# A change to a kernel

A Trainium2 kernel in raw Bass. Each change is traced through the code before it is run; then its result is given, and at the end why.

## The inputs

The reference program's inputs, by name, type and shape:

~~~text
L0_attn_x: float32 [8, 512, 128]
L0_attn_Wq: float32 [128, 128]
L0_attn_bq: float32 [128]
L0_attn_Wk: float32 [128, 128]
L0_attn_bk: float32 [128]
L0_attn_Wv: float32 [128, 128]
L0_attn_bv: float32 [128]
L0_attn_Wo: float32 [128, 128]
L0_attn_bo: float32 [128]
L0_ffn_g1: float32 [128]
L0_ffn_be1: float32 [128]
L0_ffn_mix_w: float32 [128, 128]
L0_ffn_mix_b: float32 [128]
L0_ffn_g2: float32 [128]
L0_ffn_be2: float32 [128]
L0_ffn_router_w: float32 [128, 8]
L0_ffn_w1: float32 [8, 128, 512]
L0_ffn_b1: float32 [8, 512]
L0_ffn_w2: float32 [8, 512, 128]
L0_ffn_b2: float32 [8, 128]
L0_c: float32 [8, 128]
L0_wmod: float32 [128, 768]
L1_attn_phase: float32 [4, 128]
L1_attn_Wq: float32 [128, 512]
L1_attn_bq: float32 [512]
L1_attn_Wk: float32 [128, 512]
L1_attn_bk: float32 [512]
L1_attn_Wv: float32 [128, 512]
L1_attn_bv: float32 [512]
L1_attn_Wo: float32 [512, 128]
L1_attn_bo: float32 [128]
L1_ffn_Wqkv: float32 [6, 128, 3072]
L1_ffn_q_scale: float32 [6, 64]
L1_ffn_k_scale: float32 [6, 64]
L1_ffn_Wo: float32 [6, 1024, 128]
L1_ffn_ln_g: float32 [6, 128]
L1_ffn_ln_b: float32 [6, 128]
L1_ffn_W1: float32 [6, 128, 682]
L1_ffn_b1: float32 [6, 682]
L1_ffn_W2: float32 [6, 341, 128]
L1_ffn_b2: float32 [6, 128]
L1_c: float32 [8, 128]
L1_wmod: float32 [128, 768]
~~~

## The kernel

This version passes the check below. Parts that the changes do not touch are left out, as marked.

~~~python
from contextlib import ExitStack
import numpy as np
import concourse.bass as bass
from concourse import mybir
F32 = mybir.dt.float32
BF16 = mybir.dt.bfloat16
ACT = mybir.ActivationFunctionType
ALU = mybir.AluOpType
AX_X = mybir.AxisListType.X
B, T, D = 8, 512, 128
P = 128
TT = T // P
EPS = 1e-5
BANK = 512
NEG = -1e30
H0, HD0 = 16, 8
# ... lines 17 to 19 left out
INNER = H2 * HD2
QK_SCALE = 8.0
DI = 341
PADW = WIN + 1
# ... lines 24 to 31 left out
    half = HD0 // 2
# ... lines 33 to 42 left out
    pick = np.zeros((P, H0, P), f)
# ... lines 44 to 62 left out
    scale = (base[None, :] ** power[:, None]).astype(f)
    scale = np.concatenate([scale, scale], 1)
# ... lines 65 to 73 left out
def across(v, n=P):
# ... lines 75 to 77 left out
        self.nc, self.ctx = nc, ctx
    def sb(self, ctx, name, shape, dt=F32):
        return ctx.enter_context(self.nc.sbuf_tensor(name, shape, dt))
    def ps(self, ctx, name, shape, dt=F32):
# ... lines 82 to 84 left out
def prelude(core, A, C):
# ... lines 86 to 92 left out
    S = core
    with ExitStack() as ctx:
# ... lines 95 to 108 left out
        with nc.Block() as block:
            @block.sync
            def _(sp):
                for g in range(4):
                    sp.dma_start(xt[:, 8 * g:8 * g + 8, :],
                                 A["L0_attn_x"].rearrange("b t d -> (b t) d")[1024 * g:1024 * g + 1024, :]
                                 .rearrange("(n p) d -> p n d", p=P)).then_inc(loaded, 16)
                for n, ap in (("L0_attn_bk", S.bq[:, 1:2]), ("L0_attn_bq", S.bq[:, 0:1]), ("L0_attn_bo", S.bo0[:, :])):
                    sp.dma_start(ap, column(A[n])).then_inc(small, 16)
                sp.dma_start(S.bv0[:, :], across(A["L0_attn_bv"])).then_inc(small, 16)
                sp.wait_ge(loaded, 64)
                sp.wait_ge(small, 16 * NSMALL)
            @block.gpsimd
            def _(pool):
                pool.dma_start(S.pick[:, :, :].rearrange("p h m -> p (h m)"), C["pick"]).then_inc(cast, 16)
                pool.dma_start(S.identb[:, :], C["ident"]).then_inc(cast, 16)
                pool.memset(S.xa[:, :, 0:PADW], 0.0)
                pool.memset(S.xb[:, :, 0:PADW], 0.0)
                pool.wait_ge(cast, 32)
            @block.tensor
            def _(pe):
# ... lines 130 to 142 left out
                for l in range(2):
                    for j in range(6):
                        at = (l * 6 + j) * B
                        mm = pe.matmul(pm[:, 1, at:at + B], wmod[:, l, P * j:P * j + P], sct[:, l, :],
# ... lines 147 to 198 left out
def norm_stage(core, source, target, scale, shift, batches=B):
    nc, S = core.nc, core
# ... lines 201 to 204 left out
    def stage(before):
        with ExitStack() as ctx:
# ... lines 207 to 209 left out
            with nc.Block() as block:
# ... lines 211 to 225 left out
                def _(act):
                    act.preload_act_table_set("natural_log_exp_and_others")
                    for r in range(batches // U):
# ... lines 229 to 234 left out
                        for u in range(U):
# ... lines 236 to 239 left out
                            act.activation(work[:, u, :], work[:, u, :], ACT.Exp, scale=-0.5).then_inc(rstd_ready, 1)
                @block.vector
                def _(dve):
                    for b in range(batches):
                        u = b % U
                        dve.wait_ge(rstd_ready, before + b + 1)
                        dve.tensor_tensor(work[:, u, :], pc[:, u, :], work[:, u, :], ALU.mult).then_inc(scaled, 1)
                        dve.wait_ge(scaled, before + b + 1)
                        dve.tensor_scalar(target(b), work[:, u, :], scale(b), shift(b), ALU.mult, ALU.add).then_inc(done, 1)
# ... lines 249 to 266 stand in the diff
        mb = core.sb(ctx, "a0_maxparts", [96, T], BF16)
        pt = core.sb(ctx, "a0_probs", [P, 4, T])
        os_ = core.sb(ctx, "a0_o", [P, 2, T])
        rc = core.sb(ctx, "a0_rsum", [P, TT, GH])
        on = core.sb(ctx, "a0_onorm", [P, TT, P])
        of = core.sb(ctx, "a0_of", [P, T])
        tx = core.sb(ctx, "a0_tx", [P, T])
        ring = core.ps(ctx, "a0_ring", [P, 4, BANK])
        og = core.ps(ctx, "a0_og", [P, 2, BANK])
# ... lines 276 to 405 stand in the diff
                    dve.wait_ge(sm["part_step"], k + 1)
                    dve.tensor_tensor(rem[:, 0, :], t2[0:H0, :], mb[0:H0, :], ALU.subtract).then_inc(sm["part_step"], 1)
                    dve.wait_ge(sm["part_step"], k + 2)
                    dve.tensor_copy(mid[:, :], rem[:, 0, :]).then_inc(sm["part_step"], 1)
                    dve.wait_ge(sm["part_step"], k + 3)
                    dve.tensor_copy(mb[32:32 + H0, :], mid[:, :]).then_inc(sm["part_step"], 1)
# ... lines 412 to 417 stand in the diff
                        dve.reciprocal(rc[:, :, :], t[:, :, :, HD0]).then_inc(sm["onorm_step"], 1)
                        dve.wait_ge(sm["onorm_step"], b * 8 + 2 * g + 2)
                        o = on[:, :, GH * HD0 * g:GH * HD0 * (g + 1)].rearrange("p c (j d) -> p c j d", j=GH)
                        dve.tensor_tensor(o, t[:, :, :, 0:HD0], rc[:, :, :].unsqueeze(3).broadcast_to([P, TT, GH, HD0]),
                                          ALU.mult).then_inc(sm["onorm_step"], 1)
                    dve.wait_ge(sm["y_done"], b + 1)
                    dve.tensor_scalar(tx[:, :], t2[:, :], S.bo0[:, 0:1], S.mod[:, 0, 2, bass.ds(b, 1)], ALU.add,
# ... lines 425 to 430 stand in the diff
    with ExitStack() as ctx:
        w = core.sb(ctx, "mix_w", [P, P])
        bias = core.sb(ctx, "mix_b", [P, 1])
        tmp = core.sb(ctx, "mix_tmp", [P, 4, T])
        pm = core.ps(ctx, "mix_ps", [P, 4, BANK])
        with nc.Block() as block:
            @block.sync
            def _(sp):
                sp.dma_start(w[:, :], A["L0_ffn_mix_w"]).then_inc(loaded, 16)
                sp.dma_start(bias[:, :], column(A["L0_ffn_mix_b"])).then_inc(loaded, 16)
            @block.tensor
            def _(pe):
                pe.wait_ge(loaded, 32)
                for b in range(B):
                    if b >= 4:
                        pe.wait_ge(step, b - 3)
                    pe.matmul(pm[:, b % 4, :], w[:, :], S.xa[:, b, PADW:], start=True, stop=True).then_inc(mixed, 1)
            @block.vector
            def _(dve):
                dve.wait_ge(loaded, 32)
                for b in range(B):
                    dve.wait_ge(mixed, b + 1)
                    dve.scalar_tensor_tensor(out=tmp[:, b % 4, :], in0=pm[:, b % 4, :], scalar=bias[:, 0:1],
                                             in1=S.xa[:, b, PADW:], op0=ALU.add, op1=ALU.add).then_inc(step, 1)
                    dve.wait_ge(step, b + 1)
                    dve.tensor_tensor(S.h[:, b, :], S.h[:, b, :], tmp[:, b % 4, :], ALU.add).then_inc(done, 1)
def router_stage(core, A, comb, b1t, b2t):
    nc, S = core.nc, core
    loaded = core.sem("rt_loaded")
    logits, biases, step = core.sem("rt_logits"), core.sem("rt_biases"), core.sem("rt_step")
    exp_done, turned, taken = core.sem("rt_exp"), core.sem("rt_turned"), core.sem("rt_taken")
    zeroed = core.sem("rt_zeroed")
    N = B * TT
    with ExitStack() as ctx:
# ... lines 465 to 469 left out
        mx, sm = core.sb(ctx, "rt_max", [P, N]), core.sb(ctx, "rt_sum", [P, N])
# ... lines 471 to 473 left out
        parts = core.sb(ctx, "rt_parts", [P, N, 96])
        pl = core.ps(ctx, "rt_pl", [P, BANK])
        pb = core.ps(ctx, "rt_pb", [P, BANK])
        pt = core.ps(ctx, "rt_pt", [P, 4, BANK])
        with nc.Block() as block:
            @block.sync
            def _(sp):
                sp.dma_start(w[:, :], A["L0_ffn_router_w"]).then_inc(loaded, 16)
                sp.dma_start(b1[:, :], A["L0_ffn_b1"].rearrange("e (c p) -> (e c) p", p=P)).then_inc(loaded, 16)
                sp.dma_start(b2[:, :], A["L0_ffn_b2"]).then_inc(loaded, 16)
                sp.dma_start(low[:, :], A["lower"]).then_inc(loaded, 16)
            @block.tensor
            def _(pe):
                pe.wait_ge(loaded, 64)
                for n in range(N):
                    b, c = n // TT, n % TT
                    mm = pe.matmul(pl[:, E0 * n:E0 * n + E0], S.xa[:, b, PADW + P * c:PADW + P * c + P], w[:, :],
# ... lines 491 to 502 left out
            def _(act):
                act.preload_act_table_set("natural_log_exp_and_others")
                act.wait_ge(step, 2)
                act.activation(pr[:, :, :], pr[:, :, :], ACT.Exp).then_inc(exp_done, 1)
                for b in range(B):
                    act.wait_ge(turned, b + 1)
                    act.activation(comb[:, b, :], pt[0:96, b % 4, :], ACT.Identity).then_inc(taken, 1)
            @block.gpsimd
            def _(pool):
                pool.memset(parts[:, :, :], 0.0).then_inc(zeroed, 1)
# ... lines 513 to 556 left out
def experts_stage(core, comb, w1, w2, b1t, b2t):
    nc, S = core.nc, core
    FC = F0 // P
    NH = E0 * FC
    sm = {n: core.sem("ex_" + n) for n in "h_done h_ready y_done c_done c_ready y_ready acc_ready x_ready".split()}
    with ExitStack() as ctx:
        hs = core.sb(ctx, "ex_hs", [P, 2 * FC, T])
# ... lines 564 to 567 left out
        py = core.ps(ctx, "ex_py", [P, 2, BANK])
        pc = core.ps(ctx, "ex_pc", [P, 2, BANK])
        with nc.Block() as block:
            @block.tensor
            def _(pe):
                pe.wait_ge(S.experts_loaded, 32)
                with pe.Fori(0, B) as b:
# ... lines 575 to 583 left out
                    def down(e):
                        pe.wait_ge(sm["y_ready"], b * E0 + e + 1)
                        for f in range(FC):
                            n = e * FC + f
                            pe.wait_ge(sm["h_ready"], b * NH + n + 5)
                            mm = pe.matmul(py[:, e % 2, :], w2[:, e, f, :], hs[:, n % (2 * FC), :], start=(f == 0),
# ... lines 590 to 597 left out
            def _(act):
# ... lines 599 to 601 left out
                with act.Fori(0, B) as b:
                    for e in range(E0):
# ... lines 604 to 611 left out
                        act.activation(cs[:, e % 2, :], pc[:, e % 2, :], ACT.Identity).then_inc(sm["c_ready"], 1)
            @block.vector
            def _(dve):
                dve.sem_inc(sm["y_ready"], 2)
                dve.sem_inc(sm["y_done"], 2)
                dve.sem_inc(sm["x_ready"], 1)
                with dve.Fori(0, B) as b:
                    for e in range(E0):
                        dve.wait_ge(sm["y_done"], b * E0 + e + 3)
                        dve.wait_ge(sm["c_ready"], b * E0 + e + 3)
                        dve.wait_ge(sm["acc_ready"], b * E0 + e + 1)
                        dve.scalar_tensor_tensor(out=ys[:, e % 2, :], in0=py[:, e % 2, :], scalar=b2t[:, e:e + 1],
                                                 in1=cs[:, e % 2, :], op0=ALU.add, op1=ALU.mult).then_inc(sm["y_ready"], 1)
                    dve.wait_ge(sm["acc_ready"], b * E0 + E0 + 2)
                    dve.scalar_tensor_tensor(out=S.xr[:, b, :], in0=acc[:, :], scalar=S.mod[:, 0, 5, bass.ds(b, 1)],
                                             in1=S.xr[:, b, :], op0=ALU.mult, op1=ALU.add).then_inc(sm["x_ready"], 1)
            @block.gpsimd
            def _(pool):
                pool.sem_inc(sm["acc_ready"], 2)
                with pool.Fori(0, B) as b:
                    pool.wait_ge(sm["x_ready"], b + 1)
                    for e in range(E0):
                        pool.wait_ge(sm["y_ready"], b * E0 + e + 3)
                        if e:
# ... lines 636 to 642 stand in the diff
        w2 = core.sb(ctx, "moe_w2", [P, E0, F0 // P, P])
        comb = core.sb(ctx, "moe_comb", [96, B, T], BF16)
        b1t, b2t = core.sb(ctx, "moe_b1", [P, 32]), core.sb(ctx, "moe_b2", [P, 8])
        gb = core.sb(ctx, "moe_norms", [P, 4])
        S.experts_loaded, gains = core.sem("experts_loaded"), core.sem("gains_loaded")
        with nc.Block() as block:
            @block.sync
            def _(sp):
                for i, n in enumerate(("g1", "be1", "g2", "be2")):
                    sp.dma_start(gb[:, i:i + 1], column(A["L0_ffn_" + n])).then_inc(gains, 16)
                sp.dma_start(w1[:, :, :], A["L0_ffn_w1"].rearrange("e d f -> d e f")).then_inc(S.experts_loaded, 16)
                sp.dma_start(w2[:, :, :, :], A["L0_ffn_w2"].rearrange("e (c p) d -> p e c d", p=P)).then_inc(S.experts_loaded, 16)
# ... lines 655 to 660 stand in the diff
        router_stage(core, {**A, "lower": C["lower"]}, comb, b1t, b2t)
        experts_stage(core, comb, w1, w2, b1t, b2t)
def attention1(core, A, C):
    nc, S = core.nc, core
    sm = {n: core.sem("a1_" + n) for n in ("loaded loaded_cast trig_step trig_ready sin_done hs_ready proj_done act_ready dve_ready s_done v_done "
                                           "max_ready sub_ready exp_done sum_ready rsum_ready norm_ready t_done t_ready "
                                           "v_ready o_done o_ready y_done gated x_ready start setup").split()}
    NB = T // TB
    NG = NB // 4
    SCALE = float(HD1) ** -0.5
    TWO_PI = 2 * np.pi
    TP_HI = float(np.float32(6.28125))
    TP_LO = float(TWO_PI - 6.28125)
    MAGIC = 1.5 * 2.0 ** 23
    with ExitStack() as ctx:
# ... lines 676 to 687 left out
        hs = core.sb(ctx, "a1_hs", [P, T])
# ... lines 689 to 693 left out
        at = core.sb(ctx, "a1_pt", [P, 2, 4, P])
        mx, su, rs = (core.sb(ctx, "a1_" + n, [P, 2, 4]) for n in ("max", "sum", "rsum"))
        ot = core.sb(ctx, "a1_o", [P, H1, T])
        tx = core.sb(ctx, "a1_tx", [P, T])
        ring = core.ps(ctx, "a1_ring", [P, 4, BANK])
        ps = core.ps(ctx, "a1_s", [P, 2, BANK])
        po = core.ps(ctx, "a1_po", [P, BANK])
        py = core.ps(ctx, "a1_py", [P, BANK])
        with nc.Block() as block:
# ... lines 703 to 722 left out
                    pool.tensor_copy(hs[:, :], S.h[:, b, :]).then_inc(sm["hs_ready"], 1)
# ... lines 724 to 730 left out
            def _(pe):
                pe.wait_ge(sm["loaded"], NLOAD)
                pe.wait_ge(sm["setup"], 1)
                pe.sem_inc(sm["v_done"], 1)
                pe.sem_inc(sm["t_done"], 2)
                with pe.Fori(0, B) as b:
# ... lines 737 to 748 left out
                    def scores(g):
# ... lines 750 to 755 left out
                        for i in range(4):
                            for part in range(2):
                                mm = pe.matmul(ps[:, g % 2, P * i:P * i + P],
# ... lines 759 to 764 left out
                        for h in range(H1):
                            for i in range(4):
                                at_ = TB * (4 * g + i)
                                mm = pe.matmul(ring[TB * h:TB * h + TB, g % 2, P * i:P * i + P], hs[:, at_:at_ + TB],
# ... lines 769 to 777 left out
                    def weighted(g):
# ... lines 779 to 781 left out
                        for i in range(4):
                            mm = pe.matmul(po[:, P * i:P * i + P], vs[:, g % 2, i, :], at[:, g % 2, i, :], start=True, stop=True)
# ... lines 784 to 793 left out
                    for j in range(H1):
                        mm = pe.matmul(py[:, :], wo[:, j, :], ot[:, :, :].rearrange("p h (r j) -> p h r j", j=H1)[:, :, :, j],
# ... lines 796 to 825 left out
                dve.sem_inc(sm["v_ready"], 1)
                dve.sem_inc(sm["sub_ready"], 2)
                dve.sem_inc(sm["o_ready"], 1)
                dve.sem_inc(sm["x_ready"], 1)
# ... lines 830 to 832 left out
                dve.sem_inc(sm["y_done"], 1)
# ... lines 834 to 870 left out
                            dve.tensor_reduce(mx[:, i, :], S4, AX_X, ALU.max).then_inc(sm["max_ready"], 1)
# ... lines 872 to 895 left out
                    dve.tensor_tensor(S.xr[:, b, :], S.xr[:, b, :], tx[:, :], ALU.add).then_inc(sm["x_ready"], 1)
NPAIR = H2 // 2
NT = B * TT
NW = P // WIN
class LocalAttention:
# ... lines 901 to 904 left out
        self.core = core
        self.sm = {n: core.sem("la_" + n) for n in self.NAMES}
        self.xs_ready = [core.sem("la_xs%d_ready" % i) for i in range(TT)]
        sb = lambda name, shape, dt=F32: core.sb(ctx, "la_" + name, shape, dt)
# ... lines 909 to 917 left out
        self.sq, self.t1, self.t2 = (self.work[:, i, :, :] for i in range(3))
# ... lines 919 to 925 left out
        self.mx, self.su, self.rs = (sb(n, [P, 2, NPAIR]) for n in ("max", "sum", "rsum"))
# ... lines 927 to 930 left out
        nc, S, sm = self.core.nc, self.core, self.sm
# ... lines 932 to 934 left out
            def _(sp):
                for i, n in enumerate(("cos2", "sin2")):
                    sp.dma_start(self.rope[:, i, :, :, :].rearrange("p t k d -> p (t k d)"), C[n]).then_inc(loaded, 16)
                sp.wait_ge(loaded, 32)
            @block.gpsimd
            def _(pool):
                pool.dma_start(self.maskf[:, :, :].rearrange("p n m -> p (n m)"), C["mask2"]).then_inc(cast, 16)
                pool.memset(self.qb[:, :, :, :].rearrange("p a b c -> p (a b c)"), 0.0)
                pool.memset(self.pb[:, :, :, :, :, :].rearrange("p a b c d e -> p (a b c d e)"), 0.0)
                pool.memset(self.kt[:, 0, :, 0:WIN], 0.0)
                pool.wait_ge(cast, 16)
            @block.vector
            def _(dve):
                dve.wait_ge(cast, 16)
                dve.tensor_copy(self.mask[:, :, :, :], self.maskf[:, :, :].unsqueeze(2).broadcast_to([P, 2, NPAIR, 2 * WIN])).then_inc(ready, 1)
                for n in ("qkn_ready", "cos_ready", "o_taken", "add_ready"):
                    dve.sem_inc(sm[n], 2)
                for n in ("proj_done", "s_done", "pt_done", "o_done", "y_done", "pt_taken", "x_ready", "sin_ready", "ssmax_ready",
                          "rn_ready", "pn_ready", "v_taken", "turn_done"):
                    dve.sem_inc(sm[n], 4)
    def layer(self, layer, weights_count, src, dst, A):
        nc, S, sm = self.core.nc, self.core, self.sm
# ... lines 957 to 967 left out
        with ExitStack() as ctx:
            pa = S.ps(ctx, "la_pa", [P, 4, BANK])
            ring = S.ps(ctx, "la_ring", [P, 4, BANK])
            with nc.Block() as block:
                @block.tensor
                def _(pe):
                    def project(n, b, i, k):
                        if k == 0:
                            pe.wait_ge(me.xs_ready[i], 32 * (layer * B + b) + 32)
                            pe.wait_ge(sm["x_ready"], G(n) + 1)
                        pe.wait_ge(sm["sin_ready"], 2 * G(n - 1) + k + 1 + 4)
                        for half in range(2):
                            at = INNER * k + BANK * half
                            mm = pe.matmul(pa[:, 2 * k + half, :], me.xs[:, i, WIN:], me.wqkv[:, at:at + BANK], start=True, stop=True)
                        mm.then_inc(sm["proj_done"], 1)
# ... lines 983 to 1204 left out
                def _(dve):
# ... lines 1206 to 1224 left out
                    def rope(n, i, k):
# ... lines 1226 to 1232 left out
                        t2 = me.t2[:, k, :].rearrange("p (h d) -> p h d", h=H2)
# ... lines 1234 to 1248 left out
                        dve.tensor_reduce(me.mx[:, u, :], sc, AX_X, ALU.max).then_inc(sm["max_ready"], 1)
# ... lines 1250 to 1259 left out
                    def add_x(n, b, i):
                        dve.wait_ge(sm["y_done"], G(n) + 1 + 4)
                        at = slice(PADW + P * i, PADW + P * i + P)
                        dve.tensor_tensor(dst[:, b, at], pa[:, 0, 0:P], src[:, b, at], ALU.add).then_inc(sm["x_ready"], 1)
# ... lines 1264 to 1291 left out
def ffn_layer(core, F, layer, src, dst):
    nc, S, sm = core.nc, core, F.sm
    NC = 3
    sizes = [P, P, DI - 2 * P]
    with ExitStack() as ctx:
        pa = core.ps(ctx, "ff_pa", [P, NC, BANK])
        pg = core.ps(ctx, "ff_pg", [P, NC, BANK])
        py = core.ps(ctx, "ff_py", [P, 2, BANK])
        with nc.Block() as block:
# ... lines 1301 to 1307 left out
            def _(pe):
                def one(b, u):
# ... lines 1310 to 1317 left out
                    for c in range(NC):
                        pe.wait_ge(sm["h_ready"], NC * G(b) + c + 4)
                        mm = pe.matmul(py[:, u, :], F.w2[0:sizes[c], c, :], F.hs[0:sizes[c], u, c, :], start=(c == 0),
# ... lines 1321 to 1324 left out
            def _(act):
                def one(b, u):
                    for c in range(NC):
                        act.wait_ge(sm["gate_done"], NC * G(b) + c + 1)
                        act.wait_ge(sm["h_ready"], NC * G(b) + c + 1)
                        act.activation(F.gl[0:sizes[c], c, :], pg[0:sizes[c], c, :], ACT.Gelu,
                                       bias=F.b1[0:sizes[c], 3 + c:4 + c]).then_inc(sm["gelu_ready"], 1)
                act.preload_act_table_set("gelu_and_others")
                loop(act, one)
            @block.vector
            def _(dve):
                def one(b, u):
                    dve.wait_ge(sm["y_done"], G(b) + 1)
                    for c in range(NC):
                        dve.wait_ge(sm["a_done"], NC * G(b) + c + 1)
                        dve.wait_ge(sm["gelu_ready"], NC * G(b) + c + 4)
                        dve.scalar_tensor_tensor(out=F.hs[0:sizes[c], u, c, :], in0=pa[0:sizes[c], c, :],
                                                 scalar=F.b1[0:sizes[c], c:c + 1], in1=F.gl[0:sizes[c], c, :],
                                                 op0=ALU.add, op1=ALU.mult).then_inc(sm["h_ready"], 1)
                    dve.wait_ge(sm["y_done"], G(b) + 3)
                    dve.scalar_tensor_tensor(out=dst[:, b, PADW:], in0=py[:, u, :], scalar=F.b2[:, 0:1],
                                             in1=src[:, b, PADW:], op0=ALU.add, op1=ALU.add).then_inc(sm["x_ready"], 1)
                loop(dve, one)
class FeedForward:
    def __init__(self, core, ctx, work):
        self.sm = {n: core.sem("ff_" + n) for n in "gate_done a_done gelu_ready h_ready y_done x_ready shifted".split()}
        sb = lambda name, shape: core.sb(ctx, "ff_" + name, shape)
# ... lines 1352 to 1354 left out
        self.hs = flat[:, 0:6 * T].rearrange("p (u c t) -> p u c t", u=2, c=3)
        self.gl = flat[:, 6 * T:9 * T].rearrange("p (c t) -> p c t", c=3)
def shift_stage(core, F, layer, src):
    nc, S = core.nc, core
    with nc.Block() as block:
        @block.vector
        def _(dve):
            for b in range(B):
                dve.tensor_copy(S.h[0:64, b, :], src[0:64, b, PADW:])
        @block.scalar
# ... lines 1365 to 1371 stand in the diff
    with ExitStack() as ctx:
        L = LocalAttention(core, ctx)
        F = FeedForward(core, ctx, L.work)
        def load_attention(sp, l):
# ... lines 1376 to 1388 left out
        norm_stage(S, lambda b: S.xr[:, b, :], lambda b: S.xa[:, b, PADW:],
                   lambda b: S.mod[:, 1, 4, b:b + 1], lambda b: S.mod[:, 1, 3, b:b + 1])(5 * B)
        L.setup(A, C)
        norm = norm_stage(core, lambda b: S.h[:, b, :], lambda b: S.h[:, b, :], lambda b: F.lnp[:, 0:1], lambda b: F.lnp[:, 1:2])
        with nc.Block() as block:
            @block.sync
            def _(sp):
                load_attention(sp, 0)
            @block.vector
            def _(dve):
                for n, k in (("gelu_ready", 3), ("h_ready", 3), ("x_ready", 2), ("y_done", 2)):
                    dve.sem_inc(F.sm[n], k)
        with nc.Fori(0, DEPTH) as layer:
            with nc.Block() as block:
                @block.sync
                def _(sp):
                    with nc.allow_non_contiguous_dma("small vectors turned onto the partitions"):
                        load_feedforward(sp, layer)
# ... lines 1407 to 1409 left out
                def _(sp):
                    sp.wait_ge(S.weights_f, 160 * layer + 160)
                    load_attention(sp, (layer + 1) % DEPTH)
# ... lines 1413 to 1415 left out
        with nc.Block() as block:
            @block.sync
            def _(sp):
                sp.wait_ge(S.weights_a, 64 * DEPTH + 64)
            @block.vector
            def _(dve):
# ... lines 1422 to 1428 stand in the diff
        S.xr = S.sb(ctx, "xr", [P, B, T])
        S.h = S.sb(ctx, "h", [P, B, T])
        S.xa = S.sb(ctx, "xa", [P, B, XW])
        S.xb = S.sb(ctx, "xb", [P, B, XW])
        S.ident, S.mean, S.center = (S.sb(ctx, n, [P, P]) for n in ("ident", "mean", "center"))
        S.identb = S.sb(ctx, "identb", [P, P], BF16)
        S.mod = S.sb(ctx, "mod", [P, 2, 6, B])
        S.eps = S.sb(ctx, "eps", [P, 1])
        S.half_range = S.sb(ctx, "half_range", [P, 1])
        l0 = ctx.enter_context(ExitStack())
        S.cos0, S.sin0 = (S.sb(l0, n, [P, T]) for n in ("cos0", "sin0"))
        S.swap0, S.headmask0 = S.sb(l0, "swap0", [P, P]), S.sb(l0, "headmask0", [P, H0])
        S.pick = S.sb(l0, "pick", [P, H0, P], BF16)
        S.bq = S.sb(l0, "bq", [P, 4])
        S.bo0 = S.sb(l0, "bo0", [P, 1])
        S.bv0 = S.sb(l0, "bv0", [P, P])
        S.w0 = S.sb(l0, "w0", [P, 6, P])
        S.norms = 0
        S.norm_sems = [S.sem("norm_" + n) for n in ("centered", "squared", "var", "ln", "rstd", "scaled", "done")]
        S.constants_set = S.sem("constants_set")
        with nc.Block() as block:
            @block.vector
            def _(dve):
                dve.memset(S.eps[:, :], EPS).then_inc(S.constants_set, 1)
# ... lines 1453 to 1468 stand in the diff
    with ExitStack() as ctx:
        px = core.ps(ctx, "out_px", [P, 4, BANK])
        xt = core.sb(ctx, "out_tokens", [P, B, T])
        with nc.Block() as block:
            @block.tensor
            def _(pe):
                for n in range(B):
                    if n >= 4:
                        pe.wait_ge(taken, n - 3)
                    for c in range(TT):
                        tr = pe.transpose(px[:, n % 4, P * c:P * c + P], src[:, n, P * c:P * c + P], S.ident[:, :])
                    tr.then_inc(turned, 1)
            @block.scalar
            def _(act):
                for n in range(B):
                    act.wait_ge(turned, n + 1)
                    act.activation(xt[:, n, :], px[:, n % 4, :], ACT.Identity).then_inc(taken, 1)
            @block.sync
            def _(sp):
                for n in range(B):
                    sp.wait_ge(taken, n + 1)
                    sp.dma_start(out[n].rearrange("(c p) d -> p c d", p=P),
                                 xt[:, n, :].rearrange("p (c d) -> p c d", c=TT)).then_inc(stored, 16)
                sp.wait_ge(stored, 16 * B)
# ... lines 1493 to 1515 left out
~~~

## The check

Each version is built for the chip and then run in the instruction-level simulator with its race detector on. The run must end, and the outputs must be finite and agree with the reference within bounds. A version can fail by a data race, a semaphore race, a deadlock, NaN or inf, wrong values, a read of memory that it has not written, or a refusal by the build. The simulator fills memory that was never written with NaN and refuses most reads of bytes that still belong to an earlier tile. The race detector takes semaphore waits and drains, with what follows from them, as order. Queue order serves between TensorE's matmuls and transposes, except in the row-tile case below; on another engine it does not order a compute instruction's write after an earlier compute instruction's read, whatever the distance. It also counts as data races, when nothing orders them, two engines on one PSUM bank and 32-partition quadrant, reads included; two matmuls from different row tiles of one tiling mode into one bank and quadrant; and two Pool instructions in which different Q7 cores both read or both write the same 16 partitions, the cores being counted from each operand's start partition. A wait on an engine's compute instruction covers its earlier compute instructions. Most reads of SBUF or PSUM bytes last written under another tensor's name are refused, padding included.

## Change 1, to the kernel above

~~~diff
--- before.py
+++ after.py
@@ -249,18 +249,26 @@
     return stage
 def attention0(core):
     nc, S = core.nc, core
-    names = ("proj_done rope_step q_ready v_done v_ready kmask_ready score_done max_ready maxt_done part_step gated "
-             "st_done exp_done pv_done o_ready ot_done onorm_step of_done of_ready y_done x_ready hs_ready "
-             "start").split()
+    names = ("proj_done rope_step q_ready parts_step v_done v_ready rep_done rep_taken score_done max_ready maxt_done "
+             "part_step rows_ready gated st_done exp_done pv_done o_ready ot_done onorm_step of_done of_ready y_done "
+             "x_ready hs_ready zeroed sel_ready").split()
     sm = {n: core.sem("a0_" + n) for n in names}
     NS = H0 * TT
+    NE = NS // 2
     GH = 4
+    NP = 3
+    KR = NP * NP * HD0
+    MR = 96
+    KM = MR + NP
     with ExitStack() as ctx:
         hs = core.sb(ctx, "a0_hs", [P, T])
         ta, tb = core.sb(ctx, "a0_ta", [P, 2, T]), core.sb(ctx, "a0_tb", [P, 2, T])
         qk = core.sb(ctx, "a0_qk", [P, 2, T])
+        rest = core.sb(ctx, "a0_rest", [P, 2, T])
+        parts = core.sb(ctx, "a0_parts", [P, NP, 2, T], BF16)
+        sel = core.sb(ctx, "a0_sel", [P, 2, NP, H0, KR], BF16)
+        qs = core.sb(ctx, "a0_stacked", [P, 2, H0, T], BF16)
         vv = core.sb(ctx, "a0_v", [P, TT, H0, 32])
-        km = core.sb(ctx, "a0_km", [P, H0, T])
         mx = core.sb(ctx, "a0_max", [P, TT, H0])
         rem = core.sb(ctx, "a0_rem", [H0, 2, T])
         mid = core.sb(ctx, "a0_mid", [H0, T], BF16)
@@ -276,130 +284,180 @@
         t1 = core.ps(ctx, "a0_t1", [P, BANK])
         t2 = core.ps(ctx, "a0_t2", [P, BANK])
         with nc.Block() as block:
-            def copy_out(act, b, g):
-                act.wait_ge(sm["pv_done"], b * NS + 16 * g + 16)
-                if g >= 2:
-                    act.wait_ge(sm["ot_done"], b * 4 + g - 1)
-                act.activation(os_[:, g % 2, :], og[:, g % 2, :], ACT.Identity).then_inc(sm["o_ready"], 1)
-            def maxima(dve, b, h):
-                for c in range(TT):
-                    n = h * TT + c
-                    dve.wait_ge(sm["score_done"], b * NS + n + 1)
-                    dve.tensor_reduce(mx[:, c, h:h + 1], ring[:, n % 4, :], AX_X, ALU.max, negate=True).then_inc(sm["max_ready"], 1)
+            def sequences(eng, one):
+                with eng.Fori(0, B - 1) as b:
+                    one(b, False)
+                one(B - 1, True)
+            def head_of(n):
+                return n // (GH * TT), n // GH % TT, n % GH
             @block.gpsimd
             def _(pool):
-                pool.memset(vv[:, :, :, :].rearrange("p c h m -> p (c h m)"), 0.0).then_inc(sm["start"], 1)
-                pool.wait_ge(sm["start"], 1)
-                pool.memset(vv[:, :, :, HD0:HD0 + 1], 1.0).then_inc(sm["start"], 1)
-                pool.memset(mb[:, :], 0.0).then_inc(sm["start"], 1)
-                with pool.Fori(0, B) as b:
+                pool.memset(vv[:, :, :, :].rearrange("p c h m -> p (c h m)"), 0.0).then_inc(sm["zeroed"], 1)
+                pool.wait_ge(sm["zeroed"], 1)
+                pool.memset(vv[:, :, :, HD0:HD0 + 1], 1.0).then_inc(sm["zeroed"], 1)
+                pool.memset(qs[64:P, :, :, :].rearrange("p x h t -> p (x h t)"), 0.0).then_inc(sm["zeroed"], 1)
+                pool.wait_ge(sm["zeroed"], 3)
+                pool.memset(qs[MR:KM, 1, :, :].rearrange("p h t -> p (h t)"), 1.0).then_inc(sm["zeroed"], 1)
+                pool.wait_ge(sm["zeroed"], 4)
+                pool.tensor_copy(hs[:, :], S.h[:, 0, :]).then_inc(sm["hs_ready"], 1)
+                with pool.Fori(0, B - 1) as b:
                     pool.wait_ge(sm["v_done"], b + 1)
-                    pool.tensor_copy(hs[:, :], S.h[:, b, :]).then_inc(sm["hs_ready"], 1)
+                    pool.tensor_copy(hs[:, :], S.h[:, b + 1, :]).then_inc(sm["hs_ready"], 1)
+            @block.sync
+            def _(sp):
+                def rows(b, last):
+                    sp.wait_ge(sm["part_step"], b * 6 + 6)
+                    for i in range(NP):
+                        sp.dma_start(qs[MR + i:MR + i + 1, 0, :, :].rearrange("p h t -> (p h) t"),
+                                     mb[32 * i:32 * i + H0, :]).then_inc(sm["rows_ready"], 16)
+                sequences(sp, rows)
             @block.tensor
             def _(pe):
-                pe.sem_inc(sm["v_done"], 1)
-                with pe.Fori(0, B) as b:
-                    pe.wait_ge(sm["hs_ready"], b + 1)
-                    pe.wait_ge(sm["exp_done"], b * NS + 1)
-                    for i, w in enumerate((0, 4, 1, 5)):
-                        pe.matmul(ring[:, i, :], S.w0[:, w, :], hs[:, :], start=True, stop=True).then_inc(sm["proj_done"], 1)
+                def project(b, i):
+                    if i == 0:
+                        pe.wait_ge(sm["hs_ready"], b + 1)
+                    else:
+                        pe.wait_ge(sm["rope_step"], b * 4 + i)
+                    pe.matmul(t2[:, :], S.w0[:, (0, 4, 1, 5)[i], :], hs[:, :], start=True, stop=True).then_inc(sm["proj_done"], 1)
+                def one(b, last):
                     pe.wait_ge(sm["onorm_step"], b * 8 + 1)
                     for c in range(TT):
                         mm = pe.matmul(t1[:, P * c:P * c + P], hs[:, P * c:P * c + P], S.w0[:, 2, :], start=True, stop=True)
                     mm.then_inc(sm["v_done"], 1)
-                    for n in range(NS):
-                        h, c = n // TT, n % TT
-                        if c == 0:
-                            pe.wait_ge(sm["kmask_ready"], b * H0 + h + 1)
-                        if n >= 4:
-                            pe.wait_ge(sm["max_ready"], b * NS + n - 3)
-                        pe.matmul(ring[:, n % 4, :], qk[:, 0, P * c:P * c + P], km[:, h, :], start=True,
-                                  stop=True).then_inc(sm["score_done"], 1)
-                    pe.wait_ge(sm["max_ready"], b * NS + NS)
+                    def stack(h):
+                        if h == 0:
+                            pe.wait_ge(sm["parts_step"], b * 4 + 4)
+                            pe.wait_ge(sm["o_ready"], b * 4 + 1)
+                        else:
+                            pe.wait_ge(sm["rep_taken"], b * H0 + h)
+                        for x in range(2):
+                            for i in range(NP):
+                                mm = pe.matmul(og[0:KR, x, :], sel[:, x, i, h, :], parts[:, i, x, :], start=(i == 0),
+                                               stop=(i == NP - 1))
+                        mm.then_inc(sm["rep_done"], 1)
+                    def largest(h):
+                        pe.wait_ge(sm["rep_taken"], b * H0 + h + 1)
+                        for c in range(TT):
+                            n = h * TT + c
+                            if n >= 4 and n % 2 == 0:
+                                pe.wait_ge(sm["max_ready"], b * NE + (n - 4) // 2 + 1)
+                            pe.matmul(ring[:, n % 4, :], qs[0:KR, 0, h, P * c:P * c + P], qs[0:KR, 1, h, :], start=True,
+                                      stop=True).then_inc(sm["score_done"], 1)
+                    pe.wait_ge(sm["exp_done"], b * NE + 1)
+                    for h in range(H0 + 1):
+                        if h < H0:
+                            stack(h)
+                        if h:
+                            largest(h - 1)
+                    pe.wait_ge(sm["max_ready"], b * NE + NE)
                     pe.wait_ge(sm["x_ready"], b + 1)
                     for c in range(TT):
                         tr = pe.transpose(t2[0:H0, P * c:P * c + P], mx[:, c, :], S.ident[:, :])
                     tr.then_inc(sm["maxt_done"], 1)
-                    pe.wait_ge(sm["part_step"], b * 6 + 6)
+                    pe.wait_ge(sm["rows_ready"], b * 16 * NP + 16 * NP)
                     def scores(n):
-                        h, c = n // TT, n % TT
-                        if n >= 4:
-                            pe.wait_ge(sm["exp_done"], b * NS + n - 2)
-                        pe.matmul(ring[:, n % 4, :], km[:, h, P * c:P * c + P], qk[:, 0, :], start=True, stop=False)
-                        pe.matmul(ring[:, n % 4, :], S.pick[0:96, h, :], mb[:, :], start=False,
-                                  stop=True).then_inc(sm["st_done"], 1)
+                        g, c, j = head_of(n)
+                        if n >= 4 and n % 2 == 0:
+                            pe.wait_ge(sm["exp_done"], b * NE + (n - 4) // 2 + 2)
+                        pe.matmul(ring[:, n % 4, :], qs[0:KM, 1, GH * g + j, P * c:P * c + P], qs[0:KM, 0, GH * g + j, :],
+                                  start=True, stop=True).then_inc(sm["st_done"], 1)
                     def weighted(n):
-                        h, c = n // TT, n % TT
-                        g, j = h // GH, h % GH
-                        pe.wait_ge(sm["exp_done"], b * NS + n + 2)
+                        g, c, j = head_of(n)
+                        pe.wait_ge(sm["exp_done"], b * NE + n // 2 + 2)
+                        if n == 0:
+                            pe.wait_ge(sm["v_ready"], b + 1)
                         if g >= 2 and n % (GH * TT) == 0:
-                            pe.wait_ge(sm["o_ready"], b * 4 + g - 1)
-                        pe.matmul(og[32 * j:32 * j + 32, g % 2, :], vv[:, c, h, :], pt[:, n % 4, :], start=(c == 0),
+                            pe.wait_ge(sm["o_ready"], b * 4 + g)
+                        pe.matmul(og[32 * j:32 * j + 32, g % 2, :], vv[:, c, GH * g + j, :], pt[:, n % 4, :], start=(c == 0),
                                   stop=(c == TT - 1)).then_inc(sm["pv_done"], 1)
                     def turn_out(g):
-                        pe.wait_ge(sm["o_ready"], b * 4 + g + 1)
+                        pe.wait_ge(sm["o_ready"], b * 4 + g + 2)
                         if g:
                             pe.wait_ge(sm["onorm_step"], b * 8 + 2 * g + 1)
                         for c in range(TT):
                             tr = pe.transpose(t1[:, P * c:P * c + P], os_[:, g % 2, P * c:P * c + P], S.ident[:, :])
                         tr.then_inc(sm["ot_done"], 1)
-                    LAG = 2
+                    LAG = 4
                     for n in range(NS + LAG):
                         if n < NS:
                             scores(n)
                         if n >= LAG:
                             weighted(n - LAG)
-                        if n % (GH * TT) == 6 and n > GH * TT:
+                        if n % (GH * TT) == 8 and n > GH * TT:
                             turn_out(n // (GH * TT) - 1)
+                        if not last and n in (5, 9, 13, 17):
+                            project(b + 1, n // 4 - 1)
                     turn_out(3)
                     pe.wait_ge(sm["onorm_step"], b * 8 + 9)
+                    if not last:
+                        pe.wait_ge(sm["rope_step"], b * 4 + 8)
                     for c in range(TT):
                         tr = pe.transpose(t2[:, P * c:P * c + P], on[:, c, :], S.ident[:, :])
                     tr.then_inc(sm["of_done"], 1)
                     pe.wait_ge(sm["of_ready"], b + 1)
                     pe.matmul(t2[:, :], S.w0[:, 3, :], of[:, :], start=True, stop=True).then_inc(sm["y_done"], 1)
+                for i in range(4):
+                    project(0, i)
+                pe.wait_ge(sm["zeroed"], 4)
+                pe.wait_ge(sm["sel_ready"], 7)
+                sequences(pe, one)
             @block.scalar
             def _(act):
+                def one(b, last):
+                    def copy_out(g):
+                        act.wait_ge(sm["pv_done"], b * NS + GH * TT * (g + 1))
+                        if g >= 2:
+                            act.wait_ge(sm["ot_done"], b * 4 + g - 1)
+                        act.activation(os_[:, g % 2, :], og[:, g % 2, :], ACT.Identity).then_inc(sm["o_ready"], 1)
+                    for h in range(H0):
+                        act.wait_ge(sm["rep_done"], b * H0 + h + 1)
+                        act.activation(qs[0:KR, :, h, :], og[0:KR, :, :], ACT.Identity).then_inc(sm["rep_taken"], 1)
+                    for m in range(NE):
+                        act.wait_ge(sm["st_done"], b * NS + 2 * m + 2)
+                        if m >= 2:
+                            act.wait_ge(sm["pv_done"], b * NS + 2 * m - 2)
+                        s = 2 * m % 4
+                        act.activation(pt[:, s:s + 2, :], ring[:, s:s + 2, :], ACT.Exp,
+                                       scale=float(HD0) ** -0.5).then_inc(sm["exp_done"], 1)
+                        if m % 8 == 3 and m > 8:
+                            copy_out(m // 8 - 1)
+                    copy_out(3)
+                    act.wait_ge(sm["of_done"], b + 1)
+                    act.activation(of[:, :], t2[:, :], ACT.Identity).then_inc(sm["of_ready"], 1)
                 act.preload_act_table_set("natural_log_exp_and_others")
                 act.sem_inc(sm["exp_done"], 1)
-                with act.Fori(0, B) as b:
-                    for n in range(NS):
-                        act.wait_ge(sm["st_done"], b * NS + n + 1)
-                        if n >= 4:
-                            act.wait_ge(sm["pv_done"], b * NS + n - 3)
-                        act.activation(pt[:, n % 4, :], ring[:, n % 4, :], ACT.Exp,
-                                       scale=float(HD0) ** -0.5).then_inc(sm["exp_done"], 1)
-                        if n % 16 == 5 and n > 16:
-                            copy_out(act, b, n // 16 - 1)
-                    copy_out(act, b, 3)
-                    act.wait_ge(sm["of_done"], b + 1)
-                    act.activation(of[:, :], t2[:, :], ACT.Identity).then_inc(sm["of_ready"], 1)
+                act.sem_inc(sm["o_ready"], 1)
+                act.wait_ge(sm["zeroed"], 4)
+                sequences(act, one)
             @block.vector
             def _(dve):
-                dve.sem_inc(sm["onorm_step"], 1)
-                dve.sem_inc(sm["x_ready"], 1)
-                dve.wait_ge(sm["start"], 3)
-                with dve.Fori(0, B) as b:
+                def prepare(b):
                     for i in range(2):
-                        dve.wait_ge(sm["proj_done"], b * 4 + 2 * i + 1)
-                        dve.scalar_tensor_tensor(out=ta[:, i, :], in0=ring[:, 2 * i, :], scalar=S.bq[:, i:i + 1],
-                                                 in1=S.cos0[:, :], op0=ALU.add, op1=ALU.mult).then_inc(sm["rope_step"], 1)
-                        dve.wait_ge(sm["proj_done"], b * 4 + 2 * i + 2)
-                        dve.scalar_tensor_tensor(out=tb[:, i, :], in0=ring[:, 2 * i + 1, :], scalar=S.bq[:, 2 + i:3 + i],
-                                                 in1=S.sin0[:, :], op0=ALU.add, op1=ALU.mult).then_inc(sm["rope_step"], 1)
-                        dve.wait_ge(sm["rope_step"], b * 4 + 2 * i + 2)
-                        dve.tensor_tensor(qk[:, i, :], ta[:, i, :], tb[:, i, :], ALU.add).then_inc(sm["q_ready"], 1)
-                    dve.wait_ge(sm["v_done"], b + 2)
+                        for half, (table, out) in enumerate(((S.cos0, ta), (S.sin0, tb))):
+                            dve.wait_ge(sm["proj_done"], b * 4 + 2 * i + half + 1)
+                            at = 2 * half + i
+                            dve.scalar_tensor_tensor(out=out[:, i, :], in0=t2[:, :], scalar=S.bq[:, at:at + 1], in1=table[:, :],
+                                                     op0=ALU.add, op1=ALU.mult).then_inc(sm["rope_step"], 1)
+                    dve.wait_ge(sm["rope_step"], b * 4 + 4)
+                    dve.tensor_tensor(qk[:, :, :], ta[:, :, :], tb[:, :, :], ALU.add).then_inc(sm["q_ready"], 1)
+                    dve.wait_ge(sm["q_ready"], b + 1)
+                    dve.tensor_copy(parts[:, 0, :, :], qk[:, :, :]).then_inc(sm["parts_step"], 1)
+                    dve.wait_ge(sm["parts_step"], b * 4 + 1)
+                    dve.tensor_tensor(rest[:, :, :], qk[:, :, :], parts[:, 0, :, :], ALU.subtract).then_inc(sm["parts_step"], 1)
+                    dve.wait_ge(sm["parts_step"], b * 4 + 2)
+                    dve.tensor_copy(parts[:, 1, :, :], rest[:, :, :]).then_inc(sm["parts_step"], 1)
+                    dve.wait_ge(sm["parts_step"], b * 4 + 3)
+                    dve.tensor_tensor(parts[:, 2, :, :], rest[:, :, :], parts[:, 1, :, :], ALU.subtract).then_inc(sm["parts_step"], 1)
+                def one(b, last):
+                    dve.wait_ge(sm["v_done"], b + 1)
                     dve.tensor_tensor(vv[:, :, :, 0:HD0], t1[:, :].rearrange("p (c h d) -> p c h d", c=TT, h=H0),
                                       S.bv0[:, :].rearrange("p (h d) -> p h d", h=H0).unsqueeze(1).broadcast_to([P, TT, H0, HD0]),
                                       ALU.add).then_inc(sm["v_ready"], 1)
-                    dve.wait_ge(sm["q_ready"], b * 2 + 2)
-                    for h in range(H0):
-                        dve.tensor_scalar(km[:, h, :], qk[:, 1, :], S.headmask0[:, h:h + 1], None,
-                                          ALU.mult).then_inc(sm["kmask_ready"], 1)
-                        if h:
-                            maxima(dve, b, h - 1)
-                    maxima(dve, b, H0 - 1)
+                    for m in range(NE):
+                        h, c = m // 2, m % 2 * 2
+                        dve.wait_ge(sm["score_done"], b * NS + 2 * m + 2)
+                        dve.tensor_reduce(mx[:, c:c + 2, h], ring[:, 2 * m % 4:2 * m % 4 + 2, :], AX_X, ALU.max,
+                                          negate=True).then_inc(sm["max_ready"], 1)
                     dve.wait_ge(sm["maxt_done"], b + 1)
                     k = b * 6
                     dve.tensor_copy(mb[0:H0, :], t2[0:H0, :]).then_inc(sm["part_step"], 1)
@@ -412,6 +470,8 @@
                     dve.tensor_tensor(rem[:, 1, :], rem[:, 0, :], mid[:, :], ALU.subtract).then_inc(sm["part_step"], 1)
                     dve.wait_ge(sm["part_step"], k + 5)
                     dve.tensor_copy(mb[64:64 + H0, :], rem[:, 1, :]).then_inc(sm["part_step"], 1)
+                    if not last:
+                        prepare(b + 1)
                     for g in range(4):
                         dve.wait_ge(sm["ot_done"], b * 4 + g + 1)
                         t = t1[:, :].rearrange("p (c j m) -> p c j m", c=TT, j=GH)
@@ -425,6 +485,19 @@
                                       ALU.mult).then_inc(sm["gated"], 1)
                     dve.wait_ge(sm["gated"], b + 1)
                     dve.tensor_tensor(S.xr[:, b, :], S.xr[:, b, :], tx[:, :], ALU.add).then_inc(sm["x_ready"], 1)
+                dve.sem_inc(sm["onorm_step"], 1)
+                dve.sem_inc(sm["x_ready"], 1)
+                dve.memset(sel[:, :, :, :, :].rearrange("p x i h m -> p (x i h m)"), 0.0).then_inc(sm["sel_ready"], 1)
+                dve.wait_ge(sm["sel_ready"], 1)
+                heads = S.identb[:, :].rearrange("p (h d) -> p h d", h=H0).unsqueeze(2).broadcast_to([P, H0, NP, HD0])
+                for i in range(NP):
+                    for x in range(2):
+                        block_rows = sel[:, x, i, :, :].rearrange("p h (a c d) -> p h a c d", a=NP, c=NP)
+                        rows = block_rows[:, :, i, :, :] if x == 0 else block_rows[:, :, :, i, :]
+                        dve.tensor_copy(rows, heads).then_inc(sm["sel_ready"], 1)
+                prepare(0)
+                dve.wait_ge(sm["zeroed"], 2)
+                sequences(dve, one)
 def mix_stage(core, A):
     nc, S = core.nc, core
     loaded, mixed, step, done = core.sem("mix_loaded"), core.sem("mix_done"), core.sem("mix_step"), core.sem("mix_added")
@@ -636,7 +709,7 @@
                             pool.wait_ge(sm["acc_ready"], b * E0 + e + 2)
                         pool.tensor_tensor(acc[:, :], acc[:, :] if e else S.h[:, b, :], ys[:, e % 2, :],
                                            ALU.add).then_inc(sm["acc_ready"], 1)
-def ffn0(core, A, C):
+def ffn0(core, A, C, upto):
     nc, S = core.nc, core
     with ExitStack() as ctx:
         w1 = core.sb(ctx, "moe_w1", [P, E0, F0])
@@ -655,6 +728,8 @@
                 sp.wait_ge(gains, 64)
         norm_stage(core, lambda b: S.xr[:, b, :], lambda b: S.h[:, b, :],
                    lambda b: S.mod[:, 0, 4, b:b + 1], lambda b: S.mod[:, 0, 3, b:b + 1])(B)
+        if upto < 4:
+            return
         norm_stage(core, lambda b: S.h[:, b, :], lambda b: S.xa[:, b, PADW:], lambda b: gb[:, 0:1], lambda b: gb[:, 1:2])(2 * B)
         mix_stage(core, A)
         norm_stage(core, lambda b: S.h[:, b, :], lambda b: S.xa[:, b, PADW:], lambda b: gb[:, 2:3], lambda b: gb[:, 3:4])(3 * B)
@@ -1365,7 +1440,7 @@
         def _(act):
             for b in range(B):
                 act.activation(S.h[64:P, b, :], src[64:P, b, PADW - 1:PADW - 1 + T], ACT.Identity)
-def local_layers(core, A, C):
+def local_layers(core, A, C, upto):
     nc, S = core.nc, core
     S.weights_a, S.weights_f = core.sem("weights_a"), core.sem("weights_f")
     added = core.sem("final_added")
@@ -1422,7 +1497,7 @@
                 for b in range(B):
                     dve.scalar_tensor_tensor(out=S.xr[:, b, :], in0=S.xa[:, b, PADW:], scalar=S.mod[:, 1, 5, b:b + 1],
                                              in1=S.xr[:, b, :], op0=ALU.mult, op1=ALU.add)
-def program(nc, A, C, out):
+def program(nc, A, C, out, upto=99):
     with ExitStack() as ctx:
         nc.disable_value_cache = True
         S = Core(nc, ctx)
@@ -1453,16 +1528,22 @@
                 dve.memset(S.half_range[:, :], float(0.5 * np.log(LN_RANGE))).then_inc(S.constants_set, 1)
                 dve.wait_ge(S.constants_set, 2)
         prelude(S, A, C)
-        norm_stage(S, lambda b: S.xr[:, b, :], lambda b: S.h[:, b, :],
-                   lambda b: S.mod[:, 0, 1, b:b + 1], lambda b: S.mod[:, 0, 0, b:b + 1])(0)
-        attention0(S)
-        ffn0(S, A, C)
+        if upto >= 1:
+            norm_stage(S, lambda b: S.xr[:, b, :], lambda b: S.h[:, b, :],
+                       lambda b: S.mod[:, 0, 1, b:b + 1], lambda b: S.mod[:, 0, 0, b:b + 1])(0)
+        if upto >= 2:
+            attention0(S)
+        if upto >= 3:
+            ffn0(S, A, C, upto)
         l0.close()
-        norm_stage(S, lambda b: S.xr[:, b, :], lambda b: S.h[:, b, :],
-                   lambda b: S.mod[:, 1, 1, b:b + 1], lambda b: S.mod[:, 1, 0, b:b + 1])(4 * B)
-        attention1(S, A, C)
-        local_layers(S, A, C)
-        store(S, out, S.xr)
+        if upto >= 5:
+            norm_stage(S, lambda b: S.xr[:, b, :], lambda b: S.h[:, b, :],
+                       lambda b: S.mod[:, 1, 1, b:b + 1], lambda b: S.mod[:, 1, 0, b:b + 1])(4 * B)
+        if upto >= 6:
+            attention1(S, A, C)
+        if upto >= 7:
+            local_layers(S, A, C, upto)
+        store(S, out, S.h if upto in (1, 3, 5) else S.xr)
 def store(core, out, src):
     nc, S = core.nc, core
     turned, taken, stored = core.sem("out_turned"), core.sem("out_taken"), core.sem("out_stored")
~~~

### Trace

1. Hunks in order.
 - Names and buffers: `km` goes; `rest`, `parts`, `sel`, `qs` come; NE=32, NP=3, KR=72, MR=96, KM=99.
 - Pool: four memsets on `zeroed`, then `hs` copies one sequence ahead. The memset of `mb` goes.
 - Sync: three DMAs per sequence move `mb` rows into `qs` rows 96..98, on `rows_ready`.
 - Tensor: `project` into `t2`, `stack` into `og`, `largest` and `scores` from `qs`, LAG 4, heads interleaved.
 - Scalar: copies `og` to `qs`, takes exp over two banks, and runs `copy_out`.
 - Vector: `prepare`, paired maxima, the `sel` setup.
 - The rest adds `upto=99`.

2. Space. Added: `rest` 4096, `parts` 6144, `sel` 13824, `qs` 32768 bytes; removed: `km` 32768. The net growth is 24064 bytes per partition. The printed attention buffers sum to 104256 bytes. The persistent buffers come to about 84 KiB if WIN is near 64 (its line is left out). That is well below 208 KiB. PSUM is ring 4, og 2, t1 1, t2 1, which makes eight banks.

3. `og` and `qs`. Can `stack(0)` overwrite an `og` bank that is still being copied? It waits for `o_ready` at b*4+1. With the initial 1 and four copies per sequence, that count means all earlier copies are done. `stack(h)` waits for `rep_taken` b*16+h, so the scalar read of h-1 is over. `largest(15)` waits for b*16+16 before `weighted` can use `og`. The next sequence's scalar writes to `qs` follow `rep_done`, and matmuls complete in program order, so the old score reads are covered.

4. Ring in the maxima phase. `largest` at n=4 waits for `max_ready` b*32+1, the reduce of banks 0 and 1. At n=62 it waits for b*32+30, which covers n=58 and 59. The vector engine waits for `score_done` 2m+2 and reads a pair while PE fills the other pair. Bank sharing is excluded.

5. Exp phase. Scores at n=4 wait for `exp_done` b*32+2 (initial 1 plus m=0). Exp m=2 waits for `pv_done` b*64+2, so `pt` slots 0 and 1 are free. Exp m=31 waits for 60, and PE issues `weighted(59)` at iteration 63. `copy_out(0)` follows m=11, which needs score 23; `turn_out(0)` stands at n=24. `weighted(32)` waits for `o_ready` b*4+2, which is `copy_out(0)`. There is no cycle.

6. Interleaved accumulation. For n=0..3, j is 0..3 with c=0, and each output is another 32-partition quadrant. The Trainium skill's PSUM page says a first matmul clears only the bank and the quadrants written. Four open groups are therefore independent.

7. `t2`. `project(b+1,0)` at n=5 comes after `rows_ready`, hence after all `part_step` reads of `t2`. Later projections wait for `rope_step` (b+1)*4+i. The output transposes wait for `rope_step` b*4+8. The vector engine is in `prepare(b+1)` until PE reaches n=17, before `turn_out(0)` at 24. This neither races nor hangs.

8. Row DMAs. `part_step` 6 covers all three `mb` blocks. The next `mb` write follows `maxt_done`, which follows PE's wait for the full 48 more. The three DMAs share a semaphore, but only the complete total is awaited. The destination merges a one-row partition dimension with h: 16 steps of 512 elements inside one row of 16384. How the builder lowers that leading dimension is not printed; 16*512=8192 stays in the row. The removed `mb` memset is no longer needed, since only rows 0..15, 32..47 and 64..79 are read.

9. Contents of `qs`. Scalar fills rows 0..71; rows 72..95 come from the zero memset; rows 96..98 are ones for x=1 and DMA rows for x=0. PE and scalar both wait for `zeroed` 4. `sel` is zeroed, then gets six copies, and PE waits for 7. All matmul operand pairs are bf16. Nothing unwritten is read.

10. Vector chains. `parts_step` waits separate each split, and `q_ready` covers the reads of `ta` and `tb`. `vv` writes wait for `zeroed` 2 and `v_done`.

11. Pool neighbours. The first memset of `vv` spans 128 partitions and is awaited by `pool.wait_ge(sm["zeroed"], 1)`. Next come
 `pool.memset(vv[:, :, :, HD0:HD0 + 1], 1.0)` and
 `pool.memset(qs[64:P, :, :, :]...)`, with no wait between them.
 The bytes are disjoint, but do the cores match? For `vv` the start partition is 0, so partitions 64..79 belong to core 4 and 112..127 to core 7. For `qs` the start is 64, and counted from it, partitions 64..79 belong to core 0 and 112..127 to core 3. Different cores write the same 16 partitions in two instructions. The Trainium skill's GPSIMD page says consecutive Pool instructions are no barrier: a core starts N+1 once its own share of N is done. Queue order therefore gives nothing. The check counts exactly this pair as a data race, and it even counts read pairs, so byte overlap is not required.

12. Do later waits cover it? `wait_ge(zeroed, 3)` comes after the `qs` memset is issued, and orders only the memset of rows 96..98 (core 0). `wait_ge(zeroed, 4)` protects the `hs` copy. Neither sits between the two memsets. The old `mb` memset started at partition 0, so its cores matched those of `vv`; the offset start is new here.

13. Weighing. The PE, scalar and vector handshakes close. The unordered Pool pair is present on every schedule at the start of the attention block, before any value could go wrong. The residual doubt is whether the detector needs shared bytes, and how the merged DMA destination is built. The forecast is a data race at the `vv` ones memset against the `qs[64:P]` memset.

Verdict before the run: it fails with a data race (chance of passing: 30 in 100).

### Result

The version was refused by the build.

~~~text
AssertionError: Cannot rearrange SBTensorHandle or PSumTensorHandle across different partitions
  line 306, in attention0: @block.sync
  line 313, in _: sequences(sp, rows)
  line 289, in sequences: one(b, False)
  line 311, in rows: sp.dma_start(qs[MR + i:MR + i + 1, 0, :, :].rearrange("p h t -> (p h) t"),
~~~

## Trying a fix

The build refuses the destination in `rows`: `.rearrange("p h t -> (p h) t")`, where `"(p h)"` folds SBUF partitions into a free dimension. `qs[MR + i:MR + i + 1, 0, :, :]` has one partition and 16 rows of 512; `mb[32 * i:32 * i + H0, :]` has 16 partitions. Change 1 added that line; step 8 left its lowering open. A repair must move 16 partitions into one without merging dimension 0. One `[1, T]` copy per head does so, and keeps a partition step out of the source's later dimensions. That makes 48 copies, so the tensor engine's wait must count 16*NP*H0 = 768 per sequence. No other printed line merges partitions this way. Step 11's Pool pair, hidden by the refusal, also needs a wait: `zeroed` 2 between the `vv` ones memset and the `qs[64:P]` memset.

~~~diff
--- before.py
+++ after.py
@@ -296,4 +296,5 @@
                 pool.wait_ge(sm["zeroed"], 1)
                 pool.memset(vv[:, :, :, HD0:HD0 + 1], 1.0).then_inc(sm["zeroed"], 1)
+                pool.wait_ge(sm["zeroed"], 2)
                 pool.memset(qs[64:P, :, :, :].rearrange("p x h t -> p (x h t)"), 0.0).then_inc(sm["zeroed"], 1)
                 pool.wait_ge(sm["zeroed"], 3)
@@ -309,6 +310,7 @@
                     sp.wait_ge(sm["part_step"], b * 6 + 6)
                     for i in range(NP):
-                        sp.dma_start(qs[MR + i:MR + i + 1, 0, :, :].rearrange("p h t -> (p h) t"),
-                                     mb[32 * i:32 * i + H0, :]).then_inc(sm["rows_ready"], 16)
+                        for h in range(H0):
+                            sp.dma_start(qs[MR + i:MR + i + 1, 0, h, :],
+                                         mb[32 * i + h:32 * i + h + 1, :]).then_inc(sm["rows_ready"], 16)
                 sequences(sp, rows)
             @block.tensor
@@ -355,5 +357,5 @@
                         tr = pe.transpose(t2[0:H0, P * c:P * c + P], mx[:, c, :], S.ident[:, :])
                     tr.then_inc(sm["maxt_done"], 1)
-                    pe.wait_ge(sm["rows_ready"], b * 16 * NP + 16 * NP)
+                    pe.wait_ge(sm["rows_ready"], b * 16 * NP * H0 + 16 * NP * H0)
                     def scores(n):
                         g, c, j = head_of(n)
~~~

Both sides of each copy are now one partition by 512 bf16 values, so no partition dimension is merged. The wait counts all 48 copies, and the next sequence's copies follow it through `maxt_done` and `part_step`, so no increment runs ahead. The Pool wait separates the two memsets. `rows_ready` reaches 6144 over eight sequences, which should fit. The risk left is a further fault in this large change, never yet run; a pass is more likely than not. Chance of passing: 72 in 100.

The patched version passed the check.

The run confirms that the build accepts the per-head copies and that the waits and values hold; it was not run on a chip. The patch cures the refusal by removing the merge. One copy per part becomes 16 smaller ones, and the `qs[64:P]` memset now waits for the `vv` ones memset. No run tested the added `pool.wait_ge(sm["zeroed"], 2)` alone, so its need rests on the check's rule. Clearing `qs` from partition 0 would be another untested way.

## Why change 1 failed

The deciding rule comes from the message: an SBUF or PSUM handle may not be rearranged across partitions, and the size of 1 earns no exemption. The Trainium skill's SBUF page fits it: partitions come from dim 0 alone. Before the change no row copies existed: `S.pick` and `mb` fed the maxima to a second matmul.

On a chip. The build refuses this version, so no program exists and nothing reaches a chip.

The trace in hindsight. Step 8 reached the line and described its "one-row partition dimension" merged with h, then wrote "How the builder lowers that leading dimension is not printed" and moved on. It checked that 16*512=8192 stays in the row, not whether the view was legal. Every other printed `rearrange` of an SBUF tensor keeps `p` alone in front, such as `"p h t -> p (h t)"`.

Step 11's second fault, the `vv` ones memset beside the `qs[64:P, ...]` memset on shifted cores with no wait between, was not run, since the build stopped first. By the check's stated rule it is a race. The patched version does not have it, because of the wait it adds between the two. Step 13 therefore ranked a simulator fault above a refusal that would be met first.

Step 2's 24064 and 104256 bytes recount correctly. Its persistent sum, on its own assumption about WIN, is 84252 bytes, about 82 KiB and not 84; nothing turns on it. Step 9's "All matmul operand pairs are bf16" is false: `S.w0` with `hs` or `of`, and `vv` with `pt`, are fp32 pairs, and only the products of `sel` with `parts` and of `qs` with `qs` are bf16. The two operands of each of these matmuls still share a dtype, so nothing turns on this either.

To carry over. When a change adds a `rearrange` on an SBUF or PSUM tensor or a slice of one, check that the partition dimension stays alone in front, even when its size is 1. Settle this build-time question before ranking any race.
